# A change to a kernel

A Trainium2 kernel in raw Bass. Each change is traced through the code before it is run; then its result is given, and at the end why.

## The inputs

The reference program's inputs, by name, type and shape:

~~~text
x: float32 [3125, 128]
src: int32 [103125]
dst: int32 [103125]
edge_attr_32: float32 [103125, 32]
L0_gnn_W_msg: float32 [128, 128]
L0_gnn_b_msg: float32 [128]
L0_gnn_W_att: float32 [256, 1]
L0_gnn_b_att: float32 [1]
L0_gnn_W_ih: float32 [384, 128]
L0_gnn_b_ih: float32 [384]
L0_gnn_W_hh: float32 [384, 128]
L0_gnn_b_hh: float32 [384]
L0_gnn_gamma: float32 [128]
L0_gnn_beta: float32 [128]
L2_gnn_W_self: float32 [128, 128]
L2_gnn_b_self: float32 [128]
L2_gnn_W1: float32 [128, 128]
L2_gnn_gamma1: float32 [128]
L2_gnn_beta1: float32 [128]
L2_gnn_rm1: float32 [128]
L2_gnn_rv1: float32 [128]
L2_gnn_W2: float32 [128, 128]
L2_gnn_gamma2: float32 [128]
L2_gnn_beta2: float32 [128]
L2_gnn_rm2: float32 [128]
L2_gnn_rv2: float32 [128]
L3_gnn_W_l: float32 [128, 128]
L3_gnn_W_r: float32 [128, 128]
L3_gnn_W_e: float32 [32, 128]
L3_gnn_att: float32 [8, 16]
L3_gnn_bias: float32 [128]
L3_gnn_ln1_g: float32 [128]
L3_gnn_ln1_b: float32 [128]
L3_gnn_ln2_g: float32 [128]
L3_gnn_ln2_b: float32 [128]
L3_gnn_W1: float32 [128, 256]
L3_gnn_b1: float32 [256]
L3_gnn_W2: float32 [256, 128]
L3_gnn_b2: float32 [128]
~~~

## The kernel

This version passes the check below. Parts that the changes do not touch are left out, as marked.

~~~python
from contextlib import ExitStack
import concourse.bass as bass
from concourse import mybir
F32 = mybir.dt.float32
F16 = mybir.dt.float16
BF16 = mybir.dt.bfloat16
I32 = mybir.dt.int32
I16 = mybir.dt.int16
ALU = mybir.AluOpType
ACT = mybir.ActivationFunctionType
AX = mybir.AxisListType
ENGINE = mybir.EngineType
P = 128
D = 128
HEADS = 8
CH = D // HEADS
ROW = D
TOGETHER_ROWS = 8
LINES = TOGETHER_ROWS * HEADS
# ... lines 20 to 51 left out
        self.groups = -(-(self.pairs + self.nb - 1) // 2)
# ... lines 53 to 57 left out
        self.sem, self.base, self.n = sem, base, 0
    def up(self, step=1):
        self.n += step
        return self.sem, step
    def at(self, value):
        return self.base + value
# ... lines 64 to 66 left out
        self.psum = ctx.enter_context(nc.psum_tensor("psum", [P, 8, 512], F32))
        self.bank = [self.psum[:, i, :] for i in range(8)]
# ... lines 69 to 76 left out
    def flag(self, name, gathers=False):
        if self.free[gathers]:
            sem, base = self.free[gathers].pop()
        else:
            self.names += 1
            sem, base = self.ctx.enter_context(self.nc.semaphore(f"{name}_{self.names}")), 0
        self.held.append((gathers, Signal(sem, base)))
        return self.held[-1][1]
# ... lines 85 to 98 left out
class Registers:
    def __init__(self, k, engine, row, n, top, at_once=8):
        self.k, self.engine, self.row, self.n, self.top, self.at_once = k, engine, row, n, top, at_once
        self.ready = {}
        self.fill(0)
    def fill(self, i):
        if i < self.n:
            hi = min(self.n, i + self.at_once)
            self.ready.update(zip(range(i, hi), self.k.values(self.engine, self.row, i, hi, self.top)))
    def at(self, i):
        if i % self.at_once == 0:
            self.fill(i + self.at_once)
        return self.ready.pop(i)
    def take(self, i):
        self.fill(i + self.at_once)
# ... lines 114 to 171 left out
class CountTables:
# ... lines 173 to 185 left out
    def stage(self, scope):
# ... lines 187 to 195 left out
        self.iota, self.far = sb("iota", [P, P]), sb("far", [P, s.nb * s.w])
# ... lines 197 to 201 left out
        self.before = sb("before", [P, kb, n], F16)
# ... lines 203 to 207 left out
        self.fill, self.early = sb("c_fill", [1, strides], I32), sb("c_early", [1, strides])
# ... lines 209 to 217 left out
    def sync(self, e):
# ... lines 219 to 228 left out
        e.dma_start(self.iota[:, :], io["c_iota"].partition_broadcast(P)).then_inc(*self.tables_here.up(16))
        e.dma_start(self.far[:, :], io["c_far"].partition_broadcast(P)).then_inc(*self.tables_here.up(16))
    def vector(self, e):
# ... lines 232 to 278 left out
        for to, of in ((self.lows, self.iota), (self.keys, self.far)):
# ... lines 280 to 286 left out
        at, few = self.banks_of(c), hi - lo
        cut, near = slice(lo, hi), self.near[:, c % 2, 0:few]
        bank = self.k.bank
# ... lines 290 to 302 left out
    def places(self, e):
# ... lines 304 to 311 left out
        e.tensor_scalar(self.fill[:, :], self.window[:, ::STRIDE], 3, None, ALU.logical_shift_right).then_inc(*v.up())
        t = v.n
        e.wait_ge(v.sem, v.at(t))
        for to, more in ((self.clear, 1), (self.pair, PAIRS - 1)):
            e.tensor_scalar(to[:, :], self.fill[:, :], float(more), None, ALU.add).then_inc(*v.up())
        e.tensor_scalar(self.early[:, :], self.fill[:, :], 1.0, float(wide * (s.fills - 1)),
# ... lines 318 to 323 left out
        e.scalar_tensor_tensor(self.early[:, :], self.fill[:, :], float(wide), self.early[:, :],
# ... lines 325 to 331 left out
    def tensor(self, e, c, banks_free):
        kb, bank, (lo, hi) = self.kb, self.k.bank, self.cuts[c]
        at, few = self.banks_of(c), hi - lo
# ... lines 335 to 342 left out
        for q, parts in ((0, (0,)), (1, (1,)), (2, (2, 3)), (3, ())):
# ... lines 344 to 346 left out
            for i, (b, rows) in enumerate(terms):
                deep = P if b < kb - 1 else self.last
                last = e.matmul(bank[at + q][0:rows.shape[1], 0:few], rows[0:deep, :],
                                self.before[0:deep, b, lo:hi], start=i == 0, stop=i == len(terms) - 1)
            last.then_inc(*self.summed.up())
    def scalar(self, e):
        for c, (lo, hi) in enumerate(self.cuts):
            e.wait_ge(self.summed.sem, self.summed.at(4 * c + 1))
            e.activation(self.low[:, lo:hi], self.k.bank[self.banks_of(c)][:, 0:hi - lo], ACT.Copy).then_inc(*self.lows_kept.up())
def tables(k, c):
# ... lines 357 to 361 left out
    with ExitStack() as scope:
# ... lines 363 to 365 left out
        groups = Path(k, scope, "e", io["dst_last"], 2, src_pairs, dst_pairs, 7, s.nb, 2 * s.padded)
# ... lines 367 to 375 left out
        rel, e_dst = sb("rel", [P, en, wide]), sb("dstf", [P, en, wide])
# ... lines 377 to 383 left out
        key, apart = sb("key", [P, en, wide]), sb("key_apart", [P, en, wide])
# ... lines 385 to 394 left out
        turns = [(srct, 0, srcf), (relt, 0, rel), (srct, 1, srcf), (relt, 1, rel)]
# ... lines 396 to 415 left out
        with k.nc.Block() as block:
            @block.vector
            def _(e):
# ... lines 419 to 428 left out
                for q in range(en):
                    e.tensor_scalar(rel[:, q, :], e_dst[:, q, :], e_first[:, q:q + 1], None, ALU.subtract).then_inc(*v.up())
# ... lines 431 to 434 left out
                e.tensor_copy(rel16[:, :, :], rel[:, :, :]).then_inc(*edges_ready.up())
                e.tensor_scalar(key[:, :, :], rel[:, :, :], -1.0, float(P), ALU.max, ALU.min).then_inc(*v.up())
# ... lines 437 to 445 left out
                e.tensor_tensor(apart[:, :, 1:], key[:, :, 1:], key[:, :, 0:wide - 1], ALU.not_equal).then_inc(*v.up())
                t = v.n
                e.wait_ge(v.sem, v.at(t))
                e.tensor_scalar(new16[:, 0, :, 1:], apart[:, :, 1:], NONE, None, ALU.mult).then_inc(*v.up())
                e.tensor_scalar(new16[:, 1, :, 0:wide - 1], apart[:, :, 1:], NONE, None, ALU.mult).then_inc(*v.up())
# ... lines 451 to 460 left out
                e.tensor_copy(trio[:, 2, :], rel[:, :, 0]).then_inc(*rows_ready.up())
# ... lines 462 to 580 left out
def count_matrix(k, c, counts, room, nodes, w_nodes, factors):
# ... lines 582 to 586 left out
    with ExitStack() as scope:
# ... lines 588 to 596 left out
        stats_at, moments_at, root_at, factors_at, rows_at = 4, 29, 64, 38, 90
        assert moments_at == stats_at + s.nb and factors_at < chunks and rows_at + 2 * s.nb < s.strides
        flat = k.psum[:, :, :].rearrange("p b n -> p (b n)")
        with k.nc.Block() as block:
# ... lines 601 to 607 left out
            def _(e):
                e.memset(none[:, :], 0.0).then_inc(*consts.up())
                e.memset(nodes[:, s.nb - 1, :], 0.0).then_inc(*padded.up())
                for q in range(chunks):
# ... lines 612 to 614 left out
                    for to, table, of in ((lows, c.lows, c.low), (keys, c.keys, c.key)):
# ... lines 616 to 618 left out
                        e.tensor_tensor(
                            to[:, q % ring, 0:few // 2, :, :], every.to_broadcast([P, few // 2, wide_of, 2]),
                            of_step.to_broadcast([P, few // 2, wide_of, 2]), ALU.is_equal).then_inc(*hots.up())
# ... lines 622 to 662 left out
            def _(e):
# ... lines 664 to 669 left out
                for j in range(s.strides):
# ... lines 671 to 682 left out
                    e.activation(to, of, ACT.Copy).then_inc(*copied.up())
                    if j == root_at:
                        norm.scalar(e)
                    if rows_at <= j < rows_at + 2 * s.nb and (j - rows_at) % 2 == 0:
                        norm.row(e, nodes[:, (j - rows_at) // 2, :], (j - rows_at) // 2, ACT.Relu)
                e.wait_ge(counted.sem, counted.at(s.strides))
                for fill in range(s.fills - 2, s.fills):
                    e.wait_ge(copied.sem, copied.at(copied.n))
                    pair = 2 * (fill % PAIRS)
                    few = min(STRIDE, s.windows - fill * STRIDE)
                    e.activation(columns_of(slice(fill * wide, fill * wide + few * w)),
                                 slots_of(k.psum[:, pair:pair + 2, :], few), ACT.Copy).then_inc(*copied.up())
# ... lines 695 to 702 left out
        for to, what in ((self.msg[:, 0:D], io["L0_gnn_W_msg"]), (self.msg[:, D:D + 1], io["L0_gnn_W_att"][0:D, :]),
                         (self.dst[:, :], io["L0_gnn_W_att"][D:2 * D, :]),
                         (self.b_msg[:, :], io["L0_gnn_b_msg"].partition_broadcast(P)),
                         (self.b_att[:, :], io["L0_gnn_b_att"].partition_broadcast(P))):
            e.dma_start(to, what).then_inc(*loaded.up(16))
def layer0_sums(k, x_out, nodes, ht, counts, w, gates):
# ... lines 709 to 713 left out
    with ExitStack() as scope:
# ... lines 715 to 723 left out
        sigmoid, weighted, summed, summed_out = (k.flag(x) for x in ("sigmoid", "weighted", "summed", "summed_out"))
# ... lines 725 to 730 left out
        with k.nc.Block() as block:
# ... lines 732 to 736 left out
            def _(e):
# ... lines 738 to 747 left out
                for n in range(steps):
# ... lines 749 to 752 left out
                    e.tensor_tensor(att[:, n % ring, :], att[:, n % ring, :],
                                                counts[:, i, c * wide:(c + 1) * wide], ALU.mult).then_inc(*weighted.up())
# ... lines 755 to 758 left out
            def _(e):
                e.activation(guess[:, :], w.b_att[:, :], ACT.Sigmoid)
                for b in range(s.nb):
                    e.wait_ge(turned.sem, turned.at(b + 1))
                    e.activation(ht[:, b * P:(b + 1) * P], k.bank[b % 4][:, 0:P], ACT.Copy).then_inc(*moved.up())
                for n in range(steps):
                    i, c = divmod(n, parts)
                    if n < parts:
                        e.wait_ge(spread.sem, spread.at(2 * c + 1))
                        to, of = piece(c, 0)
                        e.activation(to, of, ACT.Copy).then_inc(*kept_first.up())
# ... lines 770 to 777 left out
                for c in range(parts):
                    part_summed(e, c)
                    to, of = piece(c, 0)
                    e.activation(to, of, ACT.Copy).then_inc(*summed_out.up())
            @block.tensor
            def _(e):
# ... lines 784 to 802 left out
                for n in range(steps):
# ... lines 804 to 807 left out
                    e.wait_ge(weighted.sem, weighted.at(n + 1))
# ... lines 809 to 820 left out
        for to, what in ((self.ih[:, :], io["L0_gnn_W_ih_t"]), (self.hh[:, :], io["L0_gnn_W_hh_t"]),
                         (cols[:, 0:3], io["L0_gnn_b_ih_t"]), (cols[:, 3:6], io["L0_gnn_b_hh_t"]),
                         (cols[:, 6:7], self.k.column("L0_gnn_gamma")), (cols[:, 7:8], self.k.column("L0_gnn_beta"))):
# ... lines 824 to 942 left out
def layer0_out(k, x, nodes, ht, mix, old_here, halves, counts, norm):
# ... lines 944 to 946 left out
    groups = BlockGroups(s).all
    with ExitStack() as scope:
# ... lines 949 to 957 left out
        with k.nc.Block() as block:
# ... lines 959 to 1024 left out
            def _(e):
                e.wait_ge(shifts.sem, shifts.at(1))
                e.activation(mix.rows[:, :], k.bank[7][:, 0:D], ACT.Copy).then_inc(*shifts_kept.up())
                e.wait_ge(padded.sem, padded.at(3))
                for q in range(len(groups) + 1):
# ... lines 1030 to 1034 left out
                    if q:
# ... lines 1036 to 1041 left out
                        e.activation(halves[:, lo:hi, 0:D], nodes[:, lo:hi, :], ACT.Copy).then_inc(*high.up())
# ... lines 1043 to 1055 left out
class Halves:
# ... lines 1057 to 1060 left out
    def scalar(self, e):
        self.norm.scalar(e)
        for b in range(self.k.s.nb + 1):
            if b < self.k.s.nb:
                self.norm.row(e, self.rows[:, b, :], b, ACT.Relu)
            if b:
                e.wait_ge(self.norm.rows_done.sem, self.norm.rows_done.at(b))
                e.activation(self.halves[:, b - 1, 0:D], self.rows[:, b - 1, :], ACT.Copy).then_inc(*self.high.up())
# ... lines 1069 to 1123 left out
def layer1(k, x, rdeg, counts, first, second, norm, mlp):
# ... lines 1125 to 1127 left out
    groups = BlockGroups(s).all
    by_row = k.io["edge_t"].rearrange("i r e -> r i e")
    with ExitStack() as scope:
# ... lines 1131 to 1147 left out
        with k.nc.Block() as block:
# ... lines 1149 to 1173 left out
            def _(e):
                def norm_rows(t):
                    for g, (lo, hi) in enumerate(groups):
# ... lines 1177 to 1180 left out
                        if hi == t:
# ... lines 1182 to 1188 left out
                            e.activation(second[:, lo:hi, 0:D], rows[:, g % 2, 0:hi - lo, :], ACT.Copy).then_inc(*halved.up())
                for n in range(3):
# ... lines 1191 to 1193 left out
                    for b in range(s.nb):
# ... lines 1195 to 1203 left out
                        e.activation(tmp[0:r, q % 4, 0, :], k.bank[q % 8][0:r, D:2 * D], ACT.Copy,
                                              scale=rdeg[0:r, b:b + 1]).then_inc(*lower.up())
                        if q < len(cuts):
# ... lines 1207 to 1209 left out
                            e.activation(piece, piece, ACT.Copy, accum_out=sums[:, c:c + 1]).then_inc(*part_summed.up())
                        if n < 2:
# ... lines 1212 to 1214 left out
                            e.activation(out[0:r, b, 0:D], tmp[0:r, q % 4, 1, :], ACT.Copy).then_inc(*high.up())
# ... lines 1216 to 1290 left out
        for to, what in ((self.att[:, :], io["att_row"].partition_broadcast(P)),
                         (self.raw[:, 0, :], io["L3_gnn_W_l"]), (self.raw[:, 1, :], io["L3_gnn_W_r"]),
                         (self.cols[:, 0:1], k.column("L3_gnn_ln1_g")), (self.cols[:, 1:2], k.column("L3_gnn_ln1_b")),
                         (self.cols[:, 2:3], k.column("att_row"))):
# ... lines 1295 to 1331 left out
def layer2(k, x, rdeg, counts, halves, norm, mlp, ahead):
    s = k.s
    groups = BlockGroups(s).all
# ... lines 1335 to 1337 left out
    with ExitStack() as scope:
# ... lines 1339 to 1350 left out
        back, added, moments = k.flag("turned_back"), k.flag("added"), k.flag("moments")
# ... lines 1352 to 1354 left out
        with k.nc.Block() as block:
# ... lines 1356 to 1359 left out
            def _(e):
# ... lines 1361 to 1393 left out
                def turn_back(g):
# ... lines 1395 to 1402 left out
                    last.then_inc(*back.up())
# ... lines 1404 to 1423 left out
            def _(e):
                for t in range(s.nb + 4):
                    if t < s.nb:
# ... lines 1427 to 1431 left out
                        e.activation(tmp[0:r, t % 3, 0, :], k.bank[t % NEXT][0:r, D:2 * D], ACT.Copy,
                                              scale=rdeg[0:r, t:t + 1]).then_inc(*lower.up())
                    for g, (lo, hi) in enumerate(groups):
                        n = cols_of(g)
                        if t == hi + 1:
# ... lines 1437 to 1442 left out
                            if g:
                                e.wait_ge(back.sem, back.at(g))
                            e.activation(out[:, 0:n], own_bank[:, 0:n], ACT.Identity, bias=fac[:, 1, 1:2],
                                                scale=1.0 / F16_SCALE).then_inc(*own.up())
                        if t == (lo + 2 if hi < s.nb else hi - 1):
# ... lines 1448 to 1450 left out
                            e.activation(ht[:, 0:n], turn_bank[:, 0:n], ACT.Copy).then_inc(*rows_moved.up())
# ... lines 1452 to 1461 left out
            def _(e):
                for t in range(s.nb + 4):
# ... lines 1464 to 1470 left out
                    for g, (lo, hi) in enumerate(groups):
                        n = cols_of(g)
                        if t == hi + 3:
                            r = s.rows(hi - 1)
                            e.wait_ge(back.sem, back.at(g + 1))
# ... lines 1476 to 1500 left out
class EdgeTables:
    def __init__(self, k, scope, rows, over):
# ... lines 1503 to 1510 left out
        self.place, self.iota, self.rel = sb("place", [P, 16]), sb("iota", [P, P]), sb("rel", [P, 4 * s.padded])
        self.plan = batches(s.groups)
        self.even = sum(b.first == TOGETHER_ROWS * b.i for b in self.plan)
        self.firsts = sb("firsts", [HEADS, len(self.plan)])
# ... lines 1515 to 1518 left out
    def sync(self, e):
        k, steps = self.k, self.steps
        io = k.io
        for to, what in ((self.src[:, :], k.e_src), (self.place[:, :], io["c_step"]), (self.rel[:, :], k.e_rel),
                         (self.regs[:, :, :], k.e_regs[:, 0:steps].rearrange("(o a) n -> o a n", o=1)),
                         (self.iota[:, :], io["c_iota"].partition_broadcast(P)),
                         (self.by_pair[:, :, :, :], k.e_rows[0:2, 0:steps].rearrange("(o a) (n v) -> o a n v", o=1, v=2)),
                         *((self.firsts[:, b.i:b.i + 1], k.e_rows[2, 2 * b.first:2 * b.first + 1].partition_broadcast(HEADS))
# ... lines 1527 to 1530 left out
        e.dma_start(self.firsts[:, 0:self.even], k.e_rows[2, 0:2 * TOGETHER_ROWS * self.even].rearrange("(i v) -> i v", v=2 * TOGETHER_ROWS)[:, 0]
                    .partition_broadcast(HEADS), allow_slow_non_contiguous=True).then_inc(*self.loaded.up(16))
def project(k, x, norm, ahead, xr, xl, mean, w_e, tables, row_parts):
# ... lines 1534 to 1540 left out
    with ExitStack() as scope:
        def sb(name, shape, dt=F32):
            return k.sb(scope, name, shape, dt)
        head_of = sb("head_of", [P, HEADS])
# ... lines 1545 to 1551 left out
        both = raw[:, 0:2, :].rearrange("p j f -> p (j f)")
        with k.nc.Block() as block:
# ... lines 1554 to 1572 left out
            def _(e):
                def keep(b):
                    e.wait_ge(kept.sem, kept.at(b + 1))
                    e.activation(xr[:, b, :], k.bank[4 + b % 4][:, ROW:2 * ROW], ACT.Copy).then_inc(*kept_r.up())
# ... lines 1577 to 1596 left out
            def _(e):
                for b in range(s.nb + 2):
# ... lines 1599 to 1606 left out
                    if b >= 2:
# ... lines 1608 to 1613 left out
                        e.matmul(k.bank[4 + c % 4][:, 0:2 * ROW], ut[:, c * P:(c + 1) * P], both,
                                              start=True, stop=True).then_inc(*projected.up())
            @block.vector
            def _(e):
# ... lines 1618 to 1624 left out
                e.tensor_scalar(k.att_heads[:, LINES - HEADS:LINES], head_of[:, :], cols[:, 2:3], None, ALU.mult).then_inc(*v.up())
# ... lines 1626 to 1654 left out
RING = 24
EDGE_SLOTS = 3
# ... lines 1657 to 1662 left out
        at, rest = slice(5 * c, 5 * c + 5), self.rest
# ... lines 1664 to 1686 left out
class Batch:
    def __init__(self, i, first, n):
        self.i, self.first, self.n = i, first, n
        self.over, self.two, self.lines = first + n, i % 2, n * HEADS
def batches(groups):
    short = []
    full, rest = divmod(groups - sum(short), TOGETHER_ROWS)
    sizes = [TOGETHER_ROWS] * full + [rest] * (rest > 0) + short
    found, first = [], 0
    for i, n in enumerate(sizes):
        found.append(Batch(i, first, n))
        first += n
    return found
def schedule(plan, groups, lag, late):
    slots, u = [], 0
    while u < groups:
        t, due = len(slots), []
        while u < groups and len(due) < (2 if t >= late else 1) and t >= lag:
            if next(b for b in plan if b.first <= u < b.over).over + 6 > t:
                break
            due.append(u)
            u += 1
        slots.append(due)
    return slots
def attention(k, x, h, xr, w_e, acc, rows, own, loops, tables, row_parts):
    s, io, groups = k.s, k.io, k.s.groups
    steps = 2 * s.padded
    ring, slots, edge_slots, deep, lag = RING, 6, EDGE_SLOTS, 4, TOGETHER_ROWS + 6
    wide = D + 2 * HEADS
    scaled = D + HEADS
    cuts = s.nb // 5
    assert s.nb % 5 == 0
    here = tables.here
    full = (s.nb - 1) * P
    plan = batches(groups)
# ... lines 1722 to 1727 stand in the diff
        return next(b for b in plan if b.first <= g < b.over)
    def adds(u):
        return 2 * (u + 1) + sum(b.first <= u for b in plan)
    def new_rows(b):
        return 16 * 2 * sum(a.two == b.two and a.i <= b.i for a in plan)
    with ExitStack() as scope:
        def sb(name, shape, dt=F32):
            return k.sb(scope, name, shape, dt)
        src, regs, place, iota, rel = tables.src, tables.regs, tables.place, tables.iota, tables.rel
        by_pair, firsts, rows2, loaded, edges = tables.by_pair, tables.firsts, tables.rows2, tables.loaded, tables.edges
        rel_row, hot = sb("rel_row", [P, slots, 4 * P], I16), sb("hot", [P, 2, 4 * P], BF16)
        bent = sb("bent", [P, 3, 4 * P])
        new, trial, last = sb("new", [P, 2, 2, 4 * P], BF16), sb("trial", [P, 2, 2, 4 * P]), sb("last", [P, 2, 4 * P])
        begins = sb("begins", [1, 2, s.padded], BF16)
        line, chain, fresh = sb("line", [1, 2, HEADS, TOGETHER_ROWS + 1]), sb("chain", [1, 2, HEADS, TOGETHER_ROWS + 1]), sb("fresh", [1, 2, HEADS, TOGETHER_ROWS + 1])
        carry, taken = sb("carry", [P, 2]), sb("taken", [1, 2, P])
        fall, mask = sb("fall", [HEADS, 2, 3]), sb("mask", [HEADS, scaled])
        factor, is_first, others = sb("factor", [HEADS, scaled]), sb("is_first", [HEADS, P]), sb("others", [1, P])
        ones = sb("ones", [1, scaled])
        both, near_hot = sb("both", [P, deep, 4, wide]), sb("node_hot", [P, deep, 4, P])
        apart = sb("apart", [P, 2, 4, P], BF16)
        v, s_own = k.flag("attention_vector"), k.flag("attention_scalar")
        ready, own_here, owns = k.flag("attention_ready"), k.flag("own_rows_here"), k.flag("own_logits")
        got = [k.flag("rows_got", True) for _ in range(slots)]
        edge_here, rel_here = [k.flag("edges_here") for _ in range(edge_slots)], [k.flag("rel_here") for _ in range(slots // 2)]
        new_here = [k.flag("new_here") for _ in range(2)]
        hots, products, joined, sloped, leaky, alphas = (k.flag(q) for q in (
            "hots", "logit_products", "joined", "sloped", "leaky", "alphas"))
        trials, lines_here, lines_kept, chained = (k.flag(q) for q in (
            "trials", "lines_here", "lines_kept", "chained"))
        carries_here, carried, tops, less, exps = (k.flag(q) for q in (
# ... lines 1759 to 1765 stand in the diff
        assert 8 * LINES == 512 and 2 * LINES == P
        def summed_in(t):
            ends = [b.over - 1 for b in plan]
            return [g for g in (t - 2, t - 1) if 0 <= g < groups and (g == t - 1) == (g in ends)]
        def lap(g):
            return 16 * (g // slots + 1)
        def edge_lap(g):
            return 2 * 16 * (g // edge_slots + 1)
        def bank_of(b):
            return k.bank[2 + b.two]
        def alphas_of(b):
            return bank_of(b)[0:b.lines, :]
        def by_head(j, b):
# ... lines 1779 to 1784 stand in the diff
            b = batch_of(u)
            return weight_bank(b).rearrange("p (q v c h) -> p q v c h", q=2, v=4, h=HEADS)[:, :, :, u - b.first, :]
        def ends_of(b, j):
            return bank_of(b)[LINES:LINES + 1, j * P:j * P + b.lines]
        def carries_of(b):
            return bank_of(b)[LINES:LINES + b.lines, 2 * P:2 * P + 2]
        with k.nc.Block() as block:
            @block.sync
            def _(e):
                e.wait_ge(loaded.sem, loaded.at(here))
                pair = Registers(k, ENGINE.SP, regs[0:1, 0, :], 2 * groups, s.pairs)
                pairs_t = io["edge_t"].rearrange("q (v r) e -> (q v) r e", v=2)
                def rows_of_pair(at):
                    return pairs_t[bass.ds(at, 1), :, :].rearrange("o (t d) e -> d (o t) e", t=2)
                def fetch(g):
                    r, r2, old = g % slots, g % slots // 2, g - slots
                    two = pair.at(2 * g), pair.at(2 * g + 1)
                    if g >= edge_slots:
                        e.wait_ge(products.sem, products.at(g - edge_slots + 1))
                    for j, at in enumerate(two):
                        e.dma_start(edges[0:DE, g % edge_slots, j * 2 * P:(j + 1) * 2 * P].rearrange("d (t e) -> d t e", t=2),
                                    rows_of_pair(at)).then_inc(*edge_here[g % edge_slots].up(16))
                    if g % 2 == 0:
                        if old >= 0:
                            e.wait_ge(hots.sem, hots.at(old + 2))
                        e.dma_start(rel_row[:, r:r + 2, :], k.e_rel_rows[g:g + 2, :]
                                                        .partition_broadcast(P)).then_inc(*rel_here[r2].up(16))
                for g in range(groups):
                    b = batch_at(g, -1)
                    if b:
                        if b.i >= 2:
                            e.wait_ge(less.sem, less.at(3 * (b.i - 1)))
                        for j in range(2):
                            e.dma_start(new[0:b.lines, b.two, j, :], by_head(j, b)).then_inc(*new_here[b.two].up(16))
                    fetch(g)
                e.wait_ge(products.sem, products.at(groups))
                e.wait_ge(tables.stored.sem, tables.stored.at(tables.stored.n))
                e.dma_start(xr[:, 0:s.nb - 1, :], k.xl[0:full, :].rearrange("(b l) f -> l b f", l=P)).then_inc(*own_here.up(16))
                e.dma_start(xr[0:s.last, s.nb - 1, :], k.xl[full:s.n, :]).then_inc(*own_here.up(16))
                e.wait_ge(own_here.sem, own_here.at(32))
            @block.gpsimd
            def _(e):
                e.wait_ge(loaded.sem, loaded.at(here))
                e.wait_ge(tables.stored.sem, tables.stored.at(tables.stored.n))
                for g in range(groups):
                    r = g % slots
                    if g == tables.first:
                        e.wait_ge(ready.sem, ready.at(1))
                    if g == loops.first:
                        e.wait_ge(owns.sem, owns.at(cuts))
                    if g >= slots:
                        e.wait_ge(joined.sem, joined.at(g - slots + 1))
                    if g >= ring:
                        e.wait_ge(weighted.sem, weighted.at(g - ring + 1))
                    for j in range(4):
                        at = 4 * g + j
# ... lines 1841 to 1846 stand in the diff
                    two, z = g % 2, z_banks[g % 2]
                    blocks = [block_of.at(2 * g + j) for j in range(2)]
                    due_parts = min(2 * g + 1, s.nb - 1) // 5
                    if due_parts > min(max(2 * g - 1, 0), s.nb - 1) // 5:
                        e.wait_ge(split.sem, split.at(4 * due_parts))
                    e.wait_ge(hots.sem, hots.at(g + 1))
                    if g >= 2:
                        e.wait_ge(leaky.sem, leaky.at(g - 1))
                    for j in range(2):
                        half = slice(j * 2 * P, (j + 1) * 2 * P)
                        for q in range(3):
                            e.matmul(z[:, half], row_parts.parts[:, bass.ds(blocks[j], 1), q, :].rearrange("p o f -> p (o f)"),
                                     hot[:, two, half], start=j + q == 0, stop=False)
                    e.wait_ge(edge_here[g % edge_slots].sem, edge_here[g % edge_slots].at(edge_lap(g)))
                    e.matmul(z, w_e[:, :], edges[:, g % edge_slots, :], start=False, stop=False).then_inc(*products.up())
                def join(g):
                    z = z_banks[g % 2]
                    e.wait_ge(got[g % slots].sem, got[g % slots].at(4 * lap(g)))
                    for j in range(4):
                        final = e.matmul(z[:, j * P:(j + 1) * P], rows_at(g)[:, j * P:(j + 1) * P], k.ident[:, :],
                                         start=False, stop=j == 3, is_transpose=True)
                    final.then_inc(*joined.up())
                def head_sums(g):
                    b = batch_of(g)
                    c = g - b.first
                    low = LINES - HEADS - c * HEADS
                    e.wait_ge(leaky.sem, leaky.at(g + 1))
                    if c == 0 and b.i >= 2:
                        e.wait_ge(less.sem, less.at(3 * (b.i - 2) + 1))
                    e.matmul(bank_of(b), k.att_heads[:, low:low + P], bent[:, g % 3, :],
                             start=c == 0, stop=c == b.n - 1).then_inc(*alphas.up())
                def turn_ends(b):
                    if b.i:
                        e.wait_ge(lines_kept.sem, lines_kept.at(4 * b.i))
                    for j, at in enumerate((4 * P - 1, 0)):
                        e.wait_ge(trials.sem, trials.at(2 * b.i + j + 1))
                        e.matmul(ends_of(b, j), trial[0:b.lines, b.two, j, at:at + 1], k.ident[0:b.lines, 0:b.lines],
                                 start=True, stop=True).then_inc(*lines_here.up())
                def turn_carries(b):
                    if b.i:
                        e.wait_ge(tops.sem, tops.at(3 * b.i))
                    e.wait_ge(chained.sem, chained.at(4 * b.i + 3))
                    for j in range(2):
                        e.matmul(carries_of(b)[:, j:j + 1], taken[:, j, 0:b.lines], k.ident[0:1, 0:1],
                                 start=True, stop=True).then_inc(*carries_here.up())
                def turn_weights(b):
                    if b.i >= 2:
                        e.wait_ge(weighted.sem, weighted.at(plan[b.i - 2].over))
                        e.wait_ge(filled.sem, filled.at(plan[b.i - 2].over))
                    e.wait_ge(exps.sem, exps.at(2 * b.i + 1))
                    e.wait_ge(less.sem, less.at(3 * b.i + 2))
                    bank = weight_bank(b)
                    for j in range(4):
                        e.transpose(bank[:, j * LINES:j * LINES + b.lines], trial[0:b.lines, b.two, 1, j * P:(j + 1) * P],
                                    k.ident[0:b.lines, 0:b.lines]).then_inc(*back.up())
                    for j in range(4, 8):
                        e.transpose(bank[:, j * LINES:j * LINES + b.lines], last[0:b.lines, b.two, (j - 4) * P:(j - 3) * P],
                                    k.ident[0:b.lines, 0:b.lines]).then_inc(*back.up())
                def sum_rows(u):
                    at, bank = u % deep, sum_banks[u % 2]
                    if u >= 2:
                        e.wait_ge(added.sem, added.at(adds(u - 2)))
                    if u in begun:
                        i = begun[u].i
                        e.wait_ge(spread.sem, spread.at(3 * i + 3))
# ... lines 1912 to 1923 stand in the diff
                begin(0)
                for t in range(len(due)):
                    if t < groups:
                        join(t)
                    for g in summed_in(t):
                        head_sums(g)
                    if t + 1 < groups:
                        begin(t + 1)
                    for piece, turn in ((1, turn_ends), (2, turn_carries), (5, turn_weights)):
                        b = batch_at(t, piece)
                        if b:
                            turn(b)
                    for u in due[t]:
                        sum_rows(u)
            @block.scalar
            def _(e):
                def keep_ends(b):
                    if b.i:
                        e.wait_ge(chained.sem, chained.at(4 * b.i))
                    for j in range(2):
                        to, mark = line[:, j, :, 1:b.n + 1], fresh[:, j, :, 1:b.n + 1]
                        if j:
                            to, mark = to[:, :, ::-1], mark[:, :, ::-1]
                        e.activation(mark, begins[:, j:j + 1, b.first:b.over].to_broadcast([1, HEADS, b.n]),
                                                   ACT.Copy).then_inc(*lines_kept.up())
                        e.wait_ge(lines_here.sem, lines_here.at(2 * b.i + 2))
                        e.activation(to, ends_of(b, j).rearrange("p (c h) -> p h c", h=HEADS), ACT.Copy).then_inc(*lines_kept.up())
                def slope(g):
                    e.wait_ge(joined.sem, joined.at(g + 1))
                    if g >= 3:
                        e.wait_ge(alphas.sem, alphas.at(g - 2))
                    e.activation(bent[:, g % 3, :], z_banks[g % 2], ACT.Copy, scale=NEG_SLOPE).then_inc(*sloped.up())
                def exponentials(b):
                    e.wait_ge(less.sem, less.at(3 * b.i + 1))
# ... lines 1958 to 1963 stand in the diff
                        e.wait_ge(totals.sem, totals.at(u - deep + 1))
                    if u >= 2:
                        e.wait_ge(hot_scalar.sem, hot_scalar.at(u - 1))
                    for j in range(mine):
                        e.activation(apart[:, u % 2, j, :], iota[:, :], ACT.Abs,
                                            bias=rel[:, 4 * u + j:4 * u + j + 1], scale=-1.0).then_inc(*far.up())
                    e.wait_ge(far.sem, far.at(far.n))
                    e.activation(near_hot[:, at, 0:mine, :], apart[:, u % 2, 0:mine, :], ACT.Relu,
                                               bias=1.0, scale=-1.0).then_inc(*hot_scalar.up())
                e.wait_ge(loaded.sem, loaded.at(here))
# ... lines 1974 to 1980 stand in the diff
                    if b:
                        keep_ends(b)
# ... lines 1983 to 1988 stand in the diff
                e.memset(ones[:, :], 1.0).then_inc(*v.up())
                e.memset(line[:, :, :, 0], NONE).then_inc(*v.up())
                e.memset(fresh[:, :, :, 0], NONE).then_inc(*v.up())
                e.wait_ge(loaded.sem, loaded.at(here))
                e.tensor_reduce(begins[:, :, :], by_pair[:, :, :, :], AX.X, ALU.min).then_inc(*ready.up())
                heads = k.ident[0:HEADS, 0:HEADS]
                e.tensor_copy(mask[:, 0:D].rearrange("p (h c) -> p h c", c=CH),
                                   heads.rearrange("p (h o) -> p h o", o=1).to_broadcast([HEADS, HEADS, CH])).then_inc(*v.up())
                e.tensor_copy(mask[:, D:], heads).then_inc(*v.up())
                e.wait_ge(v.sem, v.at(v.n))
                block_of = Registers(k, ENGINE.DVE, regs[0:1, 1, :], 2 * groups, s.nb - 1)
                def one_hots(g):
                    e.wait_ge(rel_here[g % slots // 2].sem, rel_here[g % slots // 2].at(lap(g)))
                    if g >= 2:
                        e.wait_ge(products.sem, products.at(g - 1))
                    e.tensor_scalar(hot[:, g % 2, :], rel_row[:, g % slots, :], place[:, 0:1], None, ALU.is_equal).then_inc(*hots.up())
                def bend(g):
                    e.wait_ge(sloped.sem, sloped.at(g + 1))
                    e.tensor_tensor(bent[:, g % 3, :], z_banks[g % 2], bent[:, g % 3, :], ALU.max).then_inc(*leaky.up())
                def scan(b, j, initial):
                    to, at, what = trial[0:b.lines, b.two, j, :], new[0:b.lines, b.two, j, :], alphas_of(b)
                    if j:
                        to, at, what = to[:, ::-1], at[:, ::-1], what[:, ::-1]
                    return e.tensor_tensor_scan(to, at, what, initial, ALU.add, ALU.max)
                def scan_alone(b):
                    e.wait_ge(alphas.sem, alphas.at(b.over))
                    e.wait_ge(new_here[b.two].sem, new_here[b.two].at(new_rows(b)))
                    if b.i >= 2:
                        e.wait_ge(back.sem, back.at(8 * b.i - 8))
                    for j in range(2):
                        scan(b, j, NONE).then_inc(*trials.up())
                def scan_ends(b):
                    e.wait_ge(lines_kept.sem, lines_kept.at(4 * b.i + 4))
# ... lines 2022 to 2026 left out
                    for j in range(2):
# ... lines 2028 to 2030 left out
                        e.tensor_copy(taken[:, j, 0:b.lines].rearrange("p (c h) -> p h c", h=HEADS), what).then_inc(*chained.up())
# ... lines 2032 to 2034 left out
                    e.tensor_copy(carry[0:b.lines, :], carries_of(b)).then_inc(*v.up())
                    t = v.n
                    e.wait_ge(v.sem, v.at(t))
                    e.wait_ge(lines_here.sem, lines_here.at(2 * b.i + 2))
                    for j in range(2):
                        scan(b, j, carry[0:b.lines, j:j + 1]).then_inc(*tops.up())
                def below_top(b):
                    top = trial[0:b.lines, b.two, 0, :]
                    e.wait_ge(tops.sem, tops.at(3 * b.i + 2))
                    e.tensor_tensor(top, top, trial[0:b.lines, b.two, 1, :], ALU.max).then_inc(*tops.up())
                    e.wait_ge(tops.sem, tops.at(3 * b.i + 3))
                    e.tensor_tensor(trial[0:b.lines, b.two, 1, :], alphas_of(b), top, ALU.subtract).then_inc(*less.up())
                    e.tensor_tensor(fall[:, b.two, 0:1], carry[0:HEADS, 0:1], trial[0:HEADS, b.two, 0, 0:1], ALU.subtract).then_inc(*v.up())
                    t = v.n
                    e.scalar_tensor_tensor(last[0:b.lines, b.two, :], new[0:b.lines, b.two, 1, :], 0.0, top,
                                                   ALU.is_lt, ALU.mult).then_inc(*less.up())
                    e.wait_ge(v.sem, v.at(t))
                    e.scalar_tensor_tensor(fall[:, b.two, 1:2], new[0:HEADS, b.two, 0, 0:1], 0.0,
                                                   fall[:, b.two, 0:1], ALU.is_equal, ALU.mult).then_inc(*less.up())
                def spread_fall(b):
                    if b.i:
                        e.wait_ge(factors.sem, factors.at(b.i))
                    node = firsts[:, b.i:b.i + 1]
                    e.tensor_scalar(is_first[:, :], iota[0:HEADS, :], node, None, ALU.is_equal).then_inc(*spread.up())
                    e.tensor_scalar(others[:, :], iota[0:1, :], node[0:1, :], None, ALU.not_equal).then_inc(*spread.up())
                    e.wait_ge(exps.sem, exps.at(2 * b.i + 2))
                    e.tensor_scalar(factor[:, :], mask[:, :], fall[:, b.two, 2:3], None, ALU.mult).then_inc(*spread.up())
                def weigh(u):
                    at, b = u % deep, batch_of(u)
                    if u >= deep:
                        e.wait_ge(totals.sem, totals.at(u - deep + 1))
                    e.wait_ge(back.sem, back.at(8 * b.i + 8))
                    e.tensor_tensor(
                        both[:, at, :, 0:D].rearrange("p v (h c) -> p v h c", c=CH),
# ... lines 2069 to 2076 stand in the diff
                    e.wait_ge(totals.sem, totals.at(u + 1))
                    if u in begun:
                        to = blocks[0][:, 0:scaled]
                        if u:
                            e.wait_ge(added.sem, added.at(adds(u - 1)))
                        e.wait_ge(factors.sem, factors.at(begun[u].i + 1))
                        e.tensor_tensor(to, to, bank[:, 2 * wide:2 * wide + scaled], ALU.mult).then_inc(*added.up())
                    for j, to in enumerate(blocks):
                        e.wait_ge(added.sem, added.at(adds(u) - 2 + j))
                        e.tensor_tensor(to, to, bank[:, j * wide:(j + 1) * wide], ALU.add).then_inc(*added.up())
                def add_bias(i):
                    c, second = divmod(i, 2)
                    to = (x if second else h)[:, 5 * c:5 * c + 5, :]
                    e.tensor_tensor(to, to, rows_of(rows2[:, second, :], 5), ALU.add).then_inc(*v.up())
                def own_logits(c):
                    at = slice(5 * c, 5 * c + 5)
                    z_own = loops.z.rearrange("p (b f) -> p b f", f=ROW)
                    if c:
                        e.wait_ge(owns.sem, owns.at(c))
                    else:
                        e.wait_ge(split.sem, split.at(4 * (cuts - 1)))
                    e.tensor_tensor(z_own, loops.xl[:, at, :], xr[:, at, :], ALU.add).then_inc(*v.up())
                    t = v.n
                    e.wait_ge(v.sem, v.at(t))
                    e.tensor_tensor(z_own, z_own, rows_of(loops.mean, 5), ALU.add).then_inc(*v.up())
                    t = v.n
                    e.wait_ge(v.sem, v.at(t))
                    e.scalar_tensor_tensor(z_own, z_own, NEG_SLOPE, z_own, ALU.mult, ALU.max).then_inc(*v.up())
                    t = v.n
                    e.wait_ge(v.sem, v.at(t))
                    e.tensor_tensor(z_own, z_own, rows_of(k.att, 5), ALU.mult).then_inc(*v.up())
                    t = v.n
                    e.wait_ge(v.sem, v.at(t))
# ... lines 2110 to 2119 left out
                for t in range(len(due)):
                    if t > groups:
                        pieces(t, following)
                    for u in due[t]:
# ... lines 2124 to 2128 left out
                    for u in due[t - 1] if t else []:
# ... lines 2130 to 2142 left out
def feed_forward(k, x, h, acc, xr, own):
# ... lines 2144 to 2149 left out
    with ExitStack() as scope:
# ... lines 2151 to 2153 left out
        den, mid = sb("den", [P, s.nb, HEADS]), sb("mid4", [P, 2, s.nb * P])
        fall, ut = sb("own_fall", [P, 2, s.nb, HEADS]), sb("ut2", [P, s.nb * P])
# ... lines 2156 to 2165 left out
        weights, top = acc[:, :, D:D + HEADS], acc[:, :, D + HEADS:]
        run_fall, own_fall = fall[:, 0, :, :], fall[:, 1, :, :]
        def per_head(m):
            return m.rearrange("p b (h o) -> p b h o", o=1).to_broadcast([P, per, HEADS, CH])
        sums = acc[:, :, 0:D].rearrange("p b (h c) -> p b h c", c=CH)
        own_rows = xr[:, :, :].rearrange("p b (h c) -> p b h c", h=HEADS)
        own_sums = ut[:, :].rearrange("p (b h c) -> p b h c", h=HEADS, c=CH)
# ... lines 2173 to 2177 left out
        with k.nc.Block() as block:
# ... lines 2179 to 2192 left out
            def _(e):
                e.tensor_scalar(den[:, :, :], weights, 0.0, NONE, ALU.is_equal, ALU.mult).then_inc(*v.up())
# ... lines 2195 to 2349 left out
def layer3(k, x, norm, ahead):
    s = k.s
    with ExitStack() as scope:
        def sb(name, shape, dt=F32):
            return k.sb(scope, name, shape, dt)
        h, xr, own = ahead.h, sb("x_r", [P, s.nb, ROW]), sb("own", [P, s.nb, HEADS])
        acc, w_e = sb("acc", [P, s.nb, D + 2 * HEADS]), sb("w_e", [P, D])
        k.att, k.att_heads = sb("att", [P, D]), sb("att_heads", [P, LINES - HEADS + P])
# ... lines 2358 to 2391 left out
def layouts(inputs):
# ... lines 2393 to 2412 left out
    far = np.arange(s.nb)[:, None] * 2.0 * s.w + np.arange(s.w)
    a["c_ident"] = np.eye(P, dtype=np.float32)
    a["c_iota"] = np.arange(P, dtype=np.float32)
    a["c_far"] = far.reshape(-1).astype(np.float32)
# ... lines 2417 to 2431 left out
~~~

## The check

Each version is built for the chip and then run in the instruction-level simulator with its race detector on. The run must end, and the outputs must be finite and agree with the reference within bounds. A version can fail by a data race, a semaphore race, a deadlock, NaN or inf, wrong values, a read of memory that it has not written, or a refusal by the build. The simulator fills memory that was never written with NaN and refuses most reads of bytes that still belong to an earlier tile. The race detector takes semaphore waits and drains, with what follows from them, as order. Queue order serves between TensorE's matmuls and transposes, except in the row-tile case below; on another engine it does not order a compute instruction's write after an earlier compute instruction's read, whatever the distance. It also counts as data races, when nothing orders them, two engines on one PSUM bank and 32-partition quadrant, reads included; two matmuls from different row tiles of one tiling mode into one bank and quadrant; and two Pool instructions in which different Q7 cores both read or both write the same 16 partitions, the cores being counted from each operand's start partition. A wait on an engine's compute instruction covers its earlier compute instructions. Most reads of SBUF or PSUM bytes last written under another tensor's name are refused, padding included.

## Change 1, to the kernel above

~~~diff
--- before.py
+++ after.py
@@ -1722,6 +1722,7 @@
     due = schedule(plan, groups, lag, groups)
     due.append([])
     begun = {b.first: b for b in plan}
+    spared, behind = groups - TOGETHER_ROWS, lag
     def batch_at(t, piece):
         return next((b for b in plan if b.over + piece == t), None)
     def batch_of(g):
@@ -1759,7 +1760,8 @@
             "carries_here", "carried", "tops", "alpha_less", "alpha_exp"))
         back = k.flag("turned_back")
         spread, factors, filled, weighted = (k.flag(q) for q in ("spread", "factors", "filled", "weighted"))
-        far, hot_scalar = k.flag("apart"), k.flag("hot_by_scalar")
+        far, hot_scalar, hot_pool = k.flag("apart"), k.flag("hot_by_scalar"), k.flag("hot_by_pool")
+        filled_late = k.flag("filled_by_scalar")
         totals, added = k.flag("totals"), k.flag("added")
         split = k.flag("x_r_split")
         z_banks, sum_banks = (k.bank[0], k.bank[1]), (k.bank[6], k.bank[7])
@@ -1779,6 +1781,10 @@
             return k.e_new[j][b.first:b.over, :].rearrange("c (o e) -> c o e", o=1).to_broadcast([b.n, HEADS, 4 * P])
         def rows_at(g):
             return rows[:, g % ring, :]
+        def hot_of(u):
+            if u < spared:
+                return near_hot[:, u % deep, :, :]
+            return rows_at(u - behind).rearrange("p (v n) -> p v n", v=4)
         def weight_bank(b):
             return k.bank[4 + b.two]
         def turned_of(u):
@@ -1841,6 +1847,11 @@
                         e.indirect_dma_start(
                             rows[:, g % ring, j * ROW:(j + 1) * ROW], None, k.xl,
                             bass.IndirectOffsetOnAxis(ap=src[:, at:at + 1], axis=0)).then_inc(*got[r].up(16))
+                for u in range(spared, groups):
+                    e.wait_ge(weighted.sem, weighted.at(u - behind + 1))
+                    for j in range(4):
+                        e.tensor_scalar(hot_of(u)[:, j, :], iota[:, :], rel[:, 4 * u + j:4 * u + j + 1], None,
+                                        ALU.is_equal).then_inc(*hot_pool.up())
             @block.tensor
             def _(e):
                 def begin(g):
@@ -1912,12 +1923,16 @@
                         e.matmul(bank[:, 2 * wide:2 * wide + scaled], is_first[:, :], factor[:, :], start=True, stop=False)
                         e.matmul(bank[:, 2 * wide:2 * wide + scaled], others[:, :], ones[:, :],
                                             start=False, stop=True).then_inc(*factors.up())
-                    e.wait_ge(hot_scalar.sem, hot_scalar.at(u + 1))
-                    e.wait_ge(filled.sem, filled.at(u + 1))
+                    if u < spared:
+                        e.wait_ge(hot_scalar.sem, hot_scalar.at(u + 1))
+                        e.wait_ge(filled.sem, filled.at(u + 1))
+                    else:
+                        e.wait_ge(hot_pool.sem, hot_pool.at(4 * (u - spared + 1)))
+                        e.wait_ge(filled_late.sem, filled_late.at(u - spared + 1))
                     e.wait_ge(weighted.sem, weighted.at(u + 1))
                     for j in range(4):
                         to = bank[:, j // 2 * wide:(j // 2 + 1) * wide]
-                        final = e.matmul(to, near_hot[:, at, j, :], both[:, at, j, :], start=j % 2 == 0, stop=j % 2 == 1)
+                        final = e.matmul(to, hot_of(u)[:, j, :], both[:, at, j, :], start=j % 2 == 0, stop=j % 2 == 1)
                     final.then_inc(*totals.up())
                 e.wait_ge(loaded.sem, loaded.at(here))
                 block_of = Registers(k, ENGINE.PE, regs[0:1, 1, :], 2 * groups, s.nb - 1)
@@ -1958,6 +1973,11 @@
                     e.activation(trial[0:b.lines, b.two, 1, :], trial[0:b.lines, b.two, 1, :], ACT.Exp).then_inc(*exps.up())
                     e.wait_ge(less.sem, less.at(3 * b.i + 3))
                     e.activation(fall[:, b.two, 2:3], fall[:, b.two, 1:2], ACT.Exp).then_inc(*exps.up())
+                def fill_late(u):
+                    e.wait_ge(totals.sem, totals.at(u - deep + 1))
+                    e.wait_ge(back.sem, back.at(8 * batch_of(u).i + 8))
+                    e.activation(both[:, u % deep, :, D:].rearrange("p v (q h) -> p q v h", h=HEADS), turned_of(u),
+                                 ACT.Copy).then_inc(*filled_late.up())
                 def fill(u):
                     at, mine = u % deep, 4
                     if u >= deep:
@@ -1974,7 +1994,8 @@
                 e.wait_ge(ready.sem, ready.at(1))
                 for t in range(len(due)):
                     for u in (due[t + 1] if t + 1 < len(due) else []):
-                        fill(u)
+                        if u < spared:
+                            fill(u)
                     if t < groups:
                         slope(t)
                     b = batch_at(t, 1)
@@ -1983,6 +2004,9 @@
                     b = batch_at(t, 4)
                     if b:
                         exponentials(b)
+                    for u in due[t]:
+                        if u >= spared:
+                            fill_late(u)
             @block.vector
             def _(e):
                 e.memset(acc[:, :, :], 0.0).then_inc(*v.up())
@@ -2069,8 +2093,9 @@
                         rows_at(u).rearrange("p (v h c) -> p v h c", v=4, h=HEADS),
                         turned_of(u)[:, 0, :, :].rearrange("p v (h o) -> p v h o", o=1).to_broadcast([P, 4, HEADS, CH]),
                         ALU.mult).then_inc(*weighted.up())
-                    e.tensor_copy(both[:, at, :, D:].rearrange("p v (q h) -> p q v h", h=HEADS),
-                                  turned_of(u)).then_inc(*filled.up())
+                    if u < spared:
+                        e.tensor_copy(both[:, at, :, D:].rearrange("p v (q h) -> p q v h", h=HEADS),
+                                      turned_of(u)).then_inc(*filled.up())
                 def add(u):
                     bank = sum_banks[u % 2]
                     blocks = [acc[:, bass.ds(block_of.at(2 * u + j), 1), :].rearrange("p o f -> p (o f)") for j in range(2)]
~~~

### Trace

1. Hunks in order.
 - `spared, behind = groups - TOGETHER_ROWS, lag`: two constants, G-8 and 14 (G = groups).
 - Flags `hot_pool` and `filled_late` are added.
 - `hot_of(u)`: `near_hot` slot u%4 for u < G-8, else ring slot (u-14)%24 of `rows`.
 - Pool: after the gathers, 8 x 4 `tensor_scalar` writes into `rows`, with waits on `weighted` and increments of `hot_pool`.
 - PE `sum_rows`: waits on `hot_scalar`/`filled` or on `hot_pool`/`filled_late`, and reads `hot_of(u)`.
 - ScalarE `fill_late(u)`: reads `turned_of(u)` (PSUM bank 4 or 5) and writes `both[:, u%4, :, D:]`.
 - ScalarE loop: `fill` only for u < G-8, `fill_late` for the rest of `due[t]`.
 - VectorE `weigh`: the `tensor_copy` into `both[..., D:]` only for u < G-8.

2. Counts of `filled` and `hot_scalar`. Both now stop at G-8. Does any wait ask for more? `turn_weights(b)` waits `filled.at(plan[b.i - 2].over)`. With G = 8m + r and r > 0, the last batch's plan[b.i-2].over is G-r-8, below G-8. With r = 0 it is G-16. `fill(u)` waits `hot_scalar.at(u-1)` only for u < G-8, and `sum_rows` asks at most G-8. No wait starves here.

3. Counts of the new flags. `hot_pool` rises by 4 per group. The first late group u = G-8 asks `4 * (u - spared + 1)` = 4, and the last, u = G-1, asks 32. The Pool loop makes 8 x 4 = 32. `filled_late` is asked 1 to 8 and made 8 times in rising u. Each flag has one producing engine, and its increments come in order. These close.

4. Are the ring slots free for the Pool writes? For u = G-8 the slot belongs to group G-22, and for u = G-1 to group G-15. The next gathers in those slots would be G+2 to G+9, which do not exist. The slot's readers are `join(u-14)` on PE and `weigh(u-14)` on VectorE. Pool waits `weighted.at(u - behind + 1)`, the count after weigh(u-14). That weigh waited `back`, which follows `exps`, `less`, `trials`, `alphas`, `leaky`, `sloped` and `joined`, so the PE read and the gather's DMA landing are before it. At u = G-8 the value is G-21, met with no late work. WAR and WAW close.

5. Are the Pool operands legal? `iota` and `rel` are SBUF, read by ScalarE in `fill` already, and landed under `loaded`, for which Pool waits at its head. `rel[:, 4u+j]` is a [P,1] scalar. The output is 128 columns per v in SBUF, and no PSUM is touched. All operands start at partition 0, so each Q7 core keeps its own 16 partitions. Values: `fill` gives relu(1-|rel-iota|), which for whole-number rel is exactly `is_equal`. This closes.

6. Deadlock by `fill_late`? A late u has u > G-9. With t < G the schedule gives u = t-14 at most, that is G-15, so late groups fall in slots t >= G, and those of the last batch at t >= G+6. `slope`, `keep_ends` (over+1) and `exponentials` (over+4) are issued earlier on ScalarE for that batch, and `turn_weights` (over+5) earlier on PE. The wait `totals.at(u-3)` is for sum_rows(u-4), whose inputs from ScalarE are a `fill`, or a `fill_late` earlier on the same queue. With at most two groups per slot, u-4 lies at least two slots back. No cycle is visible.

7. `both` slot u%4: does `fill_late` overwrite columns still read? It waits `totals.at(u - deep + 1)`, so sum_rows(u-4) is complete. weigh(u) writes columns 0:D and `fill_late` writes D:, which are disjoint. `sum_rows` waits both `filled_late` and `weighted`. SBUF closes.

8. PSUM under `fill_late`. Its read is `turned_of(u)`, i.e. bank 4 + b.two, all 128 partitions. Before the change both reads of that bank, the multiply and the `tensor_copy` in `weigh`, were on VectorE. Now ScalarE takes the second. What orders it against the multiply, which reads `turned_of(u)[:, 0, ...]` in the same bank?
 - `fill_late(u)` waits `totals.at(u - deep + 1)` and `back.at(8 * b.i + 8)`.
 - weigh(u) waits exactly the same two values, then reads.
 - `fill_late` has no wait on `weighted`, and `weigh` has none on `filled_late`.

 Take u = G-1, the last. Both engines are released by sum_rows(G-5) and by the batch's eighth transpose. ScalarE's read and VectorE's multiply read then stand side by side on one bank, in all four quadrants.

9. Could another wait order them? ScalarE at slot t >= G has no `slope`. `fill` waits `totals`, `hot_scalar` and its own `far`, `keep_ends` waits `chained` and `lines_here`, and `exponentials` waits `less`. None of these that stands before `fill_late(u)` on ScalarE follows weigh(u). In the other direction, VectorE's `add(u)` waits `totals.at(u + 1)`, which follows `fill_late(u)`, but it stands after weigh(u). Parts of VectorE's slot loop are left out. They are unchanged, so they cannot wait on the new `filled_late`, and an older signal following `fill_late(u)` comes only through totals u+1, which itself needs weigh(u) first. So the pair stays unordered.

10. Does a read against a read count? The Trainium skill's PSUM page reports that ScalarE-read with VectorE-read on one bank and quadrant raises `PSUM_COLLISION` just as the other pairings do, even at disjoint columns, and that semaphores must guard by bank and quadrant. The check counts it as well. The rest of the kernel orders such pairs: `bend` waits `sloped` before it reads the z bank that `slope` read.

11. Does the bank's PE side hold? A later `turn_weights` into the same bank would be of batch b+2. The late groups lie in the last batch and, where r > 0, in the one before it, so no such batch exists. This closes, and the fault is only between ScalarE and VectorE.

12. Operand form of `fill_late`: an ACT Copy, PSUM to SBUF, with the same [P, 2, 4, 8] views as the VectorE copy it replaces. ScalarE reads PSUM and writes SBUF, so it is legal.

13. Weighing. Ring reuse, counts, values and progress all close. The one fault is the unordered pair weigh(u) and `fill_late(u)` on bank 4 or 5 for the last eight groups, released by the same two waits. It should be reported as a PSUM bank conflict, a data race.

Verdict before the run: it fails with a data race (chance of passing: 5 in 100).

### Result

The version failed with a data race.

~~~text
PsumBankConflict: PSUM bank conflict (core 0): Activation READ(psum) and the earlier DVE READ(psum) both use PSUM bank 5, partitions 0-31, and nothing orders them: the earlier instruction is DVE instruction #2958 and engine Activation is only synchronized with DVE instructions through #2948.
Prior Instruction I-55224 : DVE TensorCopy out=[dt.float32@both_182_set+704:[[2304, 128], [8, 2], [144, 4], [1, 8]]] in=[dt.float32@psum_set+2600:[[4096, 128], [64, 8], [1, 8]]]  update:S[filled_197]++1
Current Instruction I-48026 : ACT Activation wait:S[turned_back_194]>=208 out=[dt.float32@both_182_set+1280:[[2304, 128], [8, 2], [144, 4], [1, 8]]] in=[dt.float32@psum_set+2608:[[4096, 128], [64, 8], [1, 8]], 0, 1, 0] func=ActivationFunctionType.Copy  update:S[filled_by_scalar_202]++1
~~~

## Trying a fix

Step 8 found the fault. Here `turned_back` >= 208 gives batch 25; PSUM offset 2608 makes the ACT read `fill_late(206)` in bank 5. Offset 2600 makes the DVE read the preceding `weigh(205)` copy, so neighbouring groups need ordering too, in both directions.

~~~diff
--- before.py
+++ after.py
@@ -1975,4 +1975,5 @@
                     e.activation(fall[:, b.two, 2:3], fall[:, b.two, 1:2], ACT.Exp).then_inc(*exps.up())
                 def fill_late(u):
+                    e.wait_ge(weighted.sem, weighted.at(u + 1))
                     e.wait_ge(totals.sem, totals.at(u - deep + 1))
                     e.wait_ge(back.sem, back.at(8 * batch_of(u).i + 8))
@@ -2086,4 +2087,6 @@
                 def weigh(u):
                     at, b = u % deep, batch_of(u)
+                    if u > spared:
+                        e.wait_ge(filled_late.sem, filled_late.at(u - spared))
                     if u >= deep:
                         e.wait_ge(totals.sem, totals.at(u - deep + 1))
~~~

The reads alternate: `weigh(u)`, `fill_late(u)`, `weigh(u + 1)`. The first wait also covers the copy of `weigh(205)`, and both counts are reached. The new risk is deadlock: groups 206 and 207 fall in slot 217, before `exponentials` of the last batch in slot 218. VectorE's left-out loop likely asks for that result only afterwards. A fault hidden in the Pool writes remains possible. Chance of passing: 85 in 100.

The patched version passed the check.

The pass confirms that alternating `weigh` and `fill_late` closes the bank conflict, and the check finds no second fault in the Pool writes; the patched version was not run on a chip. The forecast guessed at VectorE's left-out loop, and no deadlock came. The patch cures the fault and gives up the overlap of the two reads. Putting `fill_late(u)` before `weigh(u)` would need more than the reverse wait: `fill_late(u)` would still have to follow the reads of the group before, and `fill_late(206)` the copy of `weigh(205)`, which `weighted.at(206)` does not cover and `filled.at(206)` does. That version was not run. Neither wait was tested alone.

## Why change 1 failed

The check and the skill's PSUM page state the deciding rule: two engines may not access one PSUM bank and quadrant unordered, reads included. Before the change, `weigh` made both reads of `turned_of(u)`, so within `attention` they were on VectorE alone. A chip would be harmed too if the reads overlap: that page measured `PSUM_COLLISION` and wrong data for a ScalarE read against a VectorE read.

The trace in hindsight. The trace's verdict was right. Steps 8 and 10 decided it: `fill_late` has no wait on VectorE's latest reads of the bank, and reads against reads count.

Step 13 is false in "The one fault is the unordered pair weigh(u) and `fill_late(u)`". The reported pair joins the preceding group's `tensor_copy` to `fill_late`, in the batch where `spared` falls. The pair that the trace named is also unordered in the code, but the message does not report it.

Step 9 is false in "comes only through totals u+1": with 214 groups, `fill_late(206)` stands in slot 217 and `exponentials(26)` in slot 218 of the same queue, so `exps` follows it too, and `spread_fall(26)` waits for that. The fault does not rest on this. Step 9 also allowed for left-out VectorE lines; the message confirms that none ordered the reported pair.

The patched version keeps the Pool writes into `rows`, `fill_late` and both new flags, which bears out steps 3, 4, 5 and 12 in the simulator.

To carry over. When a PSUM read is moved from one engine to another, check that the new reader is ordered against every access another engine makes to the same bank and quadrant, including those for neighbouring groups, even where both only read.
